# A change to a kernel

A Trainium2 kernel in Tile for eight cores. Each change is traced through the code before it is run; then its result is given, and at the end why.

## The inputs

From the reference program:

~~~python
kernel_name = 'mk_vit_tower_postln_d1_tok_img256_r4_00addf'
~~~

The reference program's inputs, by name, type and shape, before any split over the cores:

~~~text
x: bfloat16 [4, 64, 128, 64]
L0_tok_W: bfloat16 [64, 1152]
L0_attn_Wq: bfloat16 [64, 64]
L0_attn_bq: bfloat16 [64]
L0_attn_Wk: bfloat16 [64, 64]
L0_attn_bk: bfloat16 [64]
L0_attn_Wv: bfloat16 [64, 64]
L0_attn_bv: bfloat16 [64]
L0_attn_Wo: bfloat16 [64, 64]
L0_attn_bo: bfloat16 [64]
L0_ffn_sW1: bfloat16 [64, 64]
L0_ffn_sb1: bfloat16 [64]
L0_ffn_sW2: bfloat16 [64, 128]
L0_ffn_sb2: bfloat16 [128]
L0_ffn_sW3: bfloat16 [128, 64]
L0_ffn_sb3: bfloat16 [64]
L0_ffn_eW1: bfloat16 [4, 64, 128]
L0_ffn_eb1: bfloat16 [4, 128]
L0_ffn_eW2: bfloat16 [4, 128, 64]
L0_ffn_eb2: bfloat16 [4, 64]
L0_ffn_eW3: bfloat16 [4, 64, 64]
L0_ffn_eb3: bfloat16 [4, 64]
L0_ffn_gW: bfloat16 [64, 4]
L0_ffn_gb: bfloat16 [4]
~~~

## The kernel

This version passes the check below.

~~~python
import numpy as np
import ml_dtypes
import concourse.bass as bass
from concourse import mybir
F32 = mybir.dt.float32
BF = mybir.dt.bfloat16
I32 = mybir.dt.int32
AF = mybir.ActivationFunctionType
OP = mybir.AluOpType
AX = mybir.AxisListType
ET = mybir.EngineType
GROUPS = [list(range(8))]
SAFE = int(np.float32((4 * 36) ** 2).view(np.int32))
NC = 939
def input_shard_spec():
    return {"x": (("core_a", "core_b"), None, None, "hbm")}
def _consts():
    c = np.zeros((128, NC), np.float32)
    c[:, 0:128] = np.eye(128)
    for q in range(2):
        r = slice(64 * q, 64 * q + 64)
        cen = np.eye(64) - 1.0 / 64
        c[r, 128 + 64 * q : 192 + 64 * q] = 1.0 / 64
        c[r, 256:320] = cen
        c[r, 320 + 64 * q : 384 + 64 * q] = cen
    f = np.arange(9)[:, None]
    l = np.arange(16)[None, :]
    ang = 2 * np.pi * f * l / 16
    d = np.concatenate([np.cos(ang), -np.sin(ang)], 0) / 4
    for g in range(4):
        c[18 * g : 18 * g + 18, 875 + 16 * g : 891 + 16 * g] = d
    for h in range(4):
        for e in range(16):
            c[16 * h + e, 464 + 256 * (h % 2) + 32 * h + e] = 1
            c[32 * h + e, 864 + h] = 1
        c[32 * h + 16 : 32 * h + 18, 873] = 1
        c[32 * h : 32 * h + 32, 869 + h % 2] = 1
    c[0:64, 592:656] = np.eye(64)
    c[0:64, 656:720] = np.eye(64)
    t = np.where(np.arange(4)[None, :] < np.arange(4)[:, None], -1e-37, 0.0)
    t[np.arange(4), np.arange(4)] = 3e38
    c[:, 848:864] = t.reshape(1, 16)
    return c.astype(ml_dtypes.bfloat16)
def kernel(tc, ins, outs):
    nc = tc.nc
    out = outs[0]
    x = ins["x"]
    g_ = lambda n: ins["L0_" + n][(slice(None),) * len(ins["L0_" + n].shape)]
    cdram = nc.inline_tensor(_consts(), name="vt_consts")
    with (
        tc.sbuf_pool(name="sb", bufs=1) as sb,
        tc.sbuf_pool(name="wk", bufs=2) as wk,
        tc.sbuf_pool(name="pt", bufs=4) as ptp,
        tc.psum_pool(name="psS", bufs=2) as psS,
        tc.psum_pool(name="psA", bufs=2) as psA,
        tc.psum_pool(name="psM", bufs=2) as psM,
        nc.allow_non_contiguous_dma(reason="small weight layouts"),
        nc.allow_low_precision(reason="bf16 operands"),
        tc.manual_schedule(engines={ET.PE, ET.Activation, ET.DVE, ET.Pool}),
    ):
        mm = nc.tensor.matmul
        nc.scalar.preload_act_table_set("natural_log_exp_and_others")
        Wt = sb.tile([128, 16, 64], BF, name="Wt")
        wr = g_("tok_W").rearrange("(g o) (r c) -> g r o c", g=4, c=64)
        xt = sb.tile([128, 72, 32], BF, name="xt")
        cst = sb.tile([128, NC], BF, name="cst")
        wq = sb.tile([64, 3, 64], BF, name="wq")
        bcol = sb.tile([64, 4], BF, name="bcol")
        col = lambda nm: g_(nm).rearrange("(c u) -> c u", u=1)
        bvb = sb.tile([128, 64], BF, name="bvb")
        for g in range(4):
            (nc.sync, nc.scalar)[g % 2].dma_start(out=Wt[18 * g : 18 * g + 18], in_=wr[g])
        dft = cst[0:72, 875:939]
        nc.gpsimd.dma_start(out=dft, in_=cdram[0:72, 875:939])
        nc.gpsimd.dma_start(out=cst[0:64, 464:848], in_=cdram[0:64, 464:848])
        nc.gpsimd.dma_start(out=wq[:, 0], in_=g_("attn_Wq")[:, :])
        nc.gpsimd.dma_start(out=wq[:, 1], in_=g_("attn_Wk")[:, :])
        nc.gpsimd.dma_start(out=bcol[:, 2:3], in_=col("attn_bo"))
        nc.gpsimd.dma_start(out=cst[:, 848:875], in_=cdram[:, 848:875])
        for g in range(2):
            nc.sync.dma_start(out=xt[64 * g : 64 * g + 64, 0:64, :], in_=x[0, :, 64 * g : 64 * g + 64, :])
        nc.sync.dma_start(out=bcol[:, 0:1], in_=col("attn_bq"))
        nc.sync.dma_start(out=bcol[:, 1:2], in_=col("attn_bk"))
        nc.sync.dma_start(out=wq[:, 2], in_=g_("attn_Wv")[:, :])
        nc.gpsimd.dma_start(out=bvb[:], in_=g_("attn_bv").partition_broadcast(128))
        nc.sync.dma_start(out=cst[:, 0:448], in_=cdram[:, 0:448])
        warm = sb.tile([128, 512], BF, name="warm")
        nc.vector.memset(warm[:], 0.0)
        ident = cst[:, 0:128]
        VAR = cst[:, 128:256]
        CEN = cst[:, 256:320]
        CENB = cst[:, 320:448]
        EH = [cst[0:64, 464 + 256 * i : 592 + 256 * i] for i in range(2)]
        E2 = cst[0:64, 592:720]
        EYE = cst[0:64, 592:656]
        TIE = cst[:, 848:864]
        SEL = cst[:, 864:868]
        eps = sb.tile([128, 1], F32, name="eps")
        nc.vector.memset(eps[:], 1e-5)
        ones = sb.tile([128, 128], BF, name="ones")
        nc.vector.memset(ones[:], 0.0)
        nc.vector.memset(ones[0:1], 1.0)
        pid = nc.vector.partition_id()
        pair, other = pid // 2, (pid + 1) % 2
        U = [sb.tile([128, 8, 32], BF, name=f"U{b}") for b in range(2)]
        wo = sb.tile([64, 4, 32], BF, name="wo")
        nc.gpsimd.memset(wo[:], 0.0)
        V = [sb.tile([128, 2, 2, 4, 32], BF, name=f"V{s}") for s in range(2)]
        for s in range(2):
            nc.gpsimd.memset(V[s][:], 1.0)
        nc.sync.dma_start(out=wo[:, :, 0:16], in_=g_("attn_Wo").rearrange("o (h d) -> o h d", h=4))
        gW = sb.tile([128, 2, 2, 4], BF, name="gW")
        eW1 = sb.tile([128, 2, 4, 128], BF, name="eW1")
        sW1 = sb.tile([128, 2, 64], BF, name="sW1")
        sW2 = sb.tile([128, 2, 128], BF, name="sW2")
        W3 = sb.tile([128, 5, 64], BF, name="W3")
        gb = sb.tile([128, 2, 2, 4], BF, name="gb")
        b1r = sb.tile([4, 128], BF, name="b1r")
        b2r = sb.tile([2, 128], BF, name="b2r")
        sb2r = sb.tile([1, 128], BF, name="sb2r")
        b3 = sb.tile([1, 6, 64], BF, name="b3")
        eW2 = sb.tile([128, 4, 64], BF, name="eW2")
        for t in (W3, gW, gb, eW1, sW1, sW2, *U):
            nc.gpsimd.memset(t[:], 0.0)
        lo, hi = slice(0, 64), slice(64, 128)
        for e in range(2):
            nc.sync.dma_start(
                out=W3[64 * e : 64 * e + 64, e:4:2, :], in_=g_("ffn_eW3").rearrange("(p e) h o -> e h p o", p=2)[e]
            )
        nc.sync.dma_start(out=W3[:, 4, :], in_=g_("ffn_sW3")[:, :])
        nc.sync.dma_start(out=b3[:, 0:4, :], in_=g_("ffn_eb3").rearrange("(u e) o -> u e o", u=1))
        nc.sync.dma_start(out=b3[:, 4, :], in_=g_("ffn_sb3").rearrange("(u e) -> u e", u=1))
        nc.sync.dma_start(out=gW[lo, 0, 0, :], in_=g_("ffn_gW")[:, :])
        nc.sync.dma_start(out=gb[0:1, 0, 0, :], in_=g_("ffn_gb").rearrange("(u e) -> u e", u=1))
        nc.sync.dma_start(out=eW1[lo, 0], in_=g_("ffn_eW1").rearrange("e f h -> f e h"))
        nc.sync.dma_start(out=sW1[lo, 0, :], in_=g_("ffn_sW1")[:, :])
        nc.sync.dma_start(out=bcol[:, 3:4], in_=col("ffn_sb1"))
        nc.sync.dma_start(out=b1r[:], in_=g_("ffn_eb1"))
        nc.sync.dma_start(out=b2r[:], in_=g_("ffn_eb2").rearrange("(p e) h -> p (e h)", p=2))
        nc.sync.dma_start(out=sb2r[:], in_=g_("ffn_sb2").rearrange("(u e) -> u e", u=1))
        nc.sync.dma_start(out=eW2[:], in_=g_("ffn_eW2").rearrange("e h g -> h e g"))
        nc.sync.dma_start(out=sW2[lo, 0, :], in_=g_("ffn_sW2")[:, :])
        pwarm = psS.tile([128, 2, 512], F32, name="S")
        def fill(k, n=512, dst=None):
            for _ in range(k):
                mm(dst or pwarm[:, 0, 0:n], lhsT=warm[:, 0:128], rhs=warm[:, 0:n], start=True, stop=True)
        fill(6)
        fill(1, 256)
        Weff = sb.tile([128, 16, 64], BF, name="Weff")
        pT = psS.tile([128, 2, 512], F32, name="S")
        ph = [psA.tile([128, 512], F32, name="acc") for g in range(2)]
        pw = [psM.tile([128, 512], F32, name="m")[:] for _ in range(2)] + [ph[1][:, 128:512]]
        parts = ((0, 5), (5, 10), (10, 16))
        for k, (o0, o1) in enumerate(parts):
            for oo in range(o0, o1):
                for d in range(2):
                    mm(
                        pw[k][64 * d : 64 * d + 64, (oo - o0) * 64 : (oo - o0) * 64 + 64],
                        lhsT=Wt[0:72, oo, :],
                        rhs=dft,
                        start=True,
                        stop=True,
                    )
        wv_out = Weff[:].rearrange("p l (g o) -> p o g l", g=4)
        for k, (o0, o1) in enumerate(parts):
            src = pw[k][:, 0 : 64 * (o1 - o0)].rearrange("p (o g l) -> p o g l", g=4, l=16)
            (nc.scalar.copy, nc.vector.tensor_copy)[k % 2](wv_out[:, o0:o1], src)
        fill(1)
        for q in range(2):
            r = slice(64 * q, 64 * q + 64)
            for i in range(2):
                mm(pT[r, 0, 128 * i : 128 * i + 128], lhsT=wq[:, 0], rhs=EH[i], start=True, stop=True)
            for i in range(2):
                mm(pT[r, 0, 256:384], lhsT=wq[:, 1], rhs=EH[i], start=i == 0, stop=i == 1)
        WT = sb.tile([128, 512], BF, name="WT")
        bqk = sb.tile([128, 4], F32, name="bqk")
        msk = sb.tile([128, 2], F32, name="msk")
        nc.scalar.copy(WT[:, 0:384], pT[:, 0, 0:384])
        nc.vector.tensor_copy(xt[0:64, 64:72, :], xt[64:128, 0:8, :])
        nc.vector.tensor_copy(xt[64:128, 64:72, :], xt[64:128, 63:64, :].to_broadcast([64, 8, 32]))
        for l in range(16):
            for q in range(2):
                for g in range(2):
                    t0 = l + 8 * q
                    mm(
                        ph[g][64 * q : 64 * q + 64, 0:128],
                        lhsT=Weff[64 * g : 64 * g + 64, l, :],
                        rhs=xt[64 * g : 64 * g + 64, t0 : t0 + 49 : 16, :],
                        start=l == 0,
                        stop=l == 15,
                    )
        for q in range(2):
            mm(pT[64 * q : 64 * q + 64, 0, 384:448], lhsT=wq[:, 2], rhs=EYE, start=True, stop=True)
        for i in range(2):
            mm(pT[:, 0, 448 + i : 449 + i], lhsT=EH[i], rhs=bcol[:, 0:1], start=True, stop=True)
        for i in range(2):
            mm(pT[:, 0, 450:451], lhsT=EH[i], rhs=bcol[:, 1:2], start=i == 0, stop=i == 1)
        mm(pT[:, 0, 451:452], lhsT=E2, rhs=bcol[:, 2:3], start=True, stop=True)
        WqT = [WT[:, 0:128], WT[:, 128:256]]
        WkT, WvT, WoT = WT[:, 256:384], WT[:, 384:448], WT[:, 448:512]
        fill(1, 512, pT[:, 1, :])
        hc = sb.tile([128, 32, 2, 4], BF, name="hc")
        hr = sb.tile([128, 32, 2, 4], BF, name="hr")
        for g in range(2):
            src = ph[g][:, 0:128].rearrange("p (m v) -> p m v", m=4)
            nc.vector.tensor_scalar(hc[:, :, g].rearrange("p v m -> p m v"), src, 1e4, -1e4, OP.min, OP.max)
        nc.vector.tensor_tensor(bqk[:], pT[:, 0, 448:452], cst[:, 871:875], OP.add)
        nc.vector.tensor_copy(WvT, pT[:, 0, 384:448])
        hcf = hc[:].rearrange("p v g m -> p (v g m)")
        hrf = hr[:].rearrange("p v g m -> p (v g m)")
        hall = sb.tile([128, 8, 256], BF, name="hall")
        with tc.collective(replica_groups=GROUPS, shared_outs=[hall[:]], sems=1) as cc:
            (recv,) = cc.sems
            inc = cc.remote_dma_broadcast_einops(hall[:], hcf, remote_sem=recv, repeat="R p f -> S p R f")
            cc.wait_inc(recv, inc, acquire=[hall[:]])
        QT = sb.tile([128, 2, 2, 2, 128], BF, name="QT")
        KT = [sb.tile([128, 2, 2, 128], BF, name=f"KT{s}") for s in range(2)]
        def project(w, h, tile_view):
            for q in range(2):
                mm(tile_view(q), lhsT=w[64 * q : 64 * q + 64, :], rhs=h[64 * q : 64 * q + 64, :], start=True, stop=True)
        acc = [None, None]
        pq = psS.tile([128, 2, 512], F32, name="S")
        pk = [psM.tile([128, 256], F32, name="m") for q in range(2)]
        for i in range(2):
            project(WqT[i], hcf[:, 0:128], lambda q: pq[:, q, 128 * i : 128 * i + 128])
        project(WkT, hcf, lambda q: pk[q][:])
        def queries_b():
            pb = [psM.tile([128, 2, 128], F32, name="m") for q in range(2)]
            for i in range(2):
                project(WqT[i], hcf[:, 128:256], lambda q: pb[q][:, i])
            for q in range(2):
                nc.vector.tensor_tensor(
                    QT[:, :, 1, q, :], pb[q][:], bqk[:, 0:2].unsqueeze(2).to_broadcast([128, 2, 128]), OP.add
                )
        def evac_k(s, q, src, kb=slice(0, 2)):
            nc.vector.tensor_scalar(
                KT[s][:, kb, q, :], src.rearrange("p (b t) -> p b t", b=2)[:, kb], bqk[:, 2:3], None, OP.add
            )
        evac_k(0, 0, pk[0][:], slice(0, 1))
        nc.scalar.activation(QT[:, 0, 0], pq[:, :, 0:128], AF.Identity, bias=bqk[:, 0:1])
        nc.scalar.activation(QT[:, 1, 0], pq[:, :, 128:256], AF.Identity, bias=bqk[:, 1:2])
        for g in range(2):
            src = ph[g][:, 0:128].rearrange("p (m v) -> p m v", m=4)
            nc.vector.tensor_scalar(hr[:, :, g].rearrange("p v m -> p m v"), src, bqk[:, 3:4], None, OP.add)
        acc[0] = psA.tile([128, 512], F32, name="acc")
        evac_k(0, 0, pk[0][:], slice(1, 2))
        def project_v(s, h):
            pv = [psM.tile([128, 2, 64], F32, name="m") for q in range(2)]
            for q in range(2):
                for b in range(2):
                    r = slice(64 * q, 64 * q + 64)
                    mm(pv[q][:, b], lhsT=h[r, b * 128 : b * 128 + 128], rhs=WvT[r, :], start=True, stop=True)
            for q in range(2):
                nc.vector.tensor_tensor(
                    V[s][:, q, :, :, 0:16],
                    pv[q][:].rearrange("p b (h d) -> p b h d", h=4),
                    bvb[:].rearrange("p (h d) -> p h d", h=4).unsqueeze(1).to_broadcast([128, 2, 4, 16]),
                    OP.add,
                )
        def scores(S, b, s, q, kb, i):
            for j in range(2):
                r = slice(64 * j, 64 * j + 64)
                mm(
                    S[:, j, i * 256 : i * 256 + 256],
                    lhsT=KT[s][r, kb, q, :],
                    rhs=QT[r, i, b].rearrange("p q t -> p (q t)"),
                    start=True,
                    stop=True,
                )
        def av(acc, P, s, q, kb, heads, first, last):
            for h in heads:
                mm(
                    acc[32 * h : 32 * h + 32, 0:256],
                    lhsT=V[s][:, q, kb, h, :],
                    rhs=P[:, h // 2, (h % 2) * 256 : (h % 2) * 256 + 256],
                    start=first,
                    stop=last,
                )
        TILES = [(s, q, kb) for s in range(2) for q in range(2) for kb in range(2)]
        def new_s(b, t):
            S = psS.tile([128, 2, 512], F32, name="S")
            scores(S, b, *TILES[t], 0)
            return S
        def do_exp(S, between=None):
            P = ptp.tile([128, 2, 512], BF, name="P")
            if between == "pieces":
                for i in range(2):
                    for j in range(2):
                        c = slice(256 * i, 256 * i + 256)
                        nc.scalar.activation(P[:, j, c], S[:, j, c], AF.Exp, scale=0.25)
                return P
            for c in (slice(0, 256), slice(256, 512)) if between else (slice(0, 512),):
                nc.scalar.activation(P[:, :, c], S[:, :, c], AF.Exp, scale=0.25)
                if between:
                    between.pop(0)()
            return P
        flat = out.rearrange("b t o -> (b t o)").rearrange("(r b p f) -> b p r f", r=8, b=2, p=64)
        class Tail:
            def __init__(self, b, A):
                self.b, self.A, self.last = b, A, b == 1
                self.h1 = [wk.tile([128, 2, 256], BF, name=f"h1{p}") for p in range(2)]
                self.h2 = [wk.tile([128, 256], BF, name=f"h2{p}") for p in range(2)]
                self.m1, self.m2, self.m3 = {}, {}, {}
                self.T = wk.tile([128, 8, 32], F32, name="T")
                self.rec = wk.tile([128, 8], F32, name="rec")
                self.aT = wk.tile([128, 256], BF, name="aT")
                self.prod = [wk.tile([128, 4, 64], BF, name=f"prod{q}") for q in range(2)]
            def small(self, name, shape=(128, 2, 4), dt=F32):
                if not hasattr(self, name):
                    setattr(self, name, wk.tile(list(shape), dt, name=name))
                return getattr(self, name)
            def turn(self):
                nc.vector.transpose(self.T[:].rearrange("p k r -> p (k r)"), self.A[:, 0:256])
            def norm(self, fill=None):
                b = self.b
                fill = fill or [lambda: None] * 4
                T, rec, aT = self.T, self.rec, self.aT
                fill[0]()
                nc.vector.reciprocal(rec[:], T[:, :, 16])
                fill[1]()
                nc.vector.tensor_tensor(
                    U[b][:, :, 0:16], T[:, :, 0:16], rec[:].unsqueeze(2).to_broadcast([128, 8, 16]), OP.mult
                )
                fill[2]()
                nc.vector.transpose(aT[:], U[b][:].rearrange("p k r -> p (k r)"))
                fill[3]()
            def zr(self):
                for q in range(2):
                    r = slice(64 * q, 64 * q + 64)
                    res = hrf[r, self.b * 128 : self.b * 128 + 128]
                    mm(self.A[r, 256:384], lhsT=CEN[r, :], rhs=res, start=True, stop=False)
            def z(self, fill=lambda: None):
                A = self.A
                for q in range(2):
                    r = slice(64 * q, 64 * q + 64)
                    mm(A[r, 256:384], lhsT=WoT, rhs=self.aT[:, q * 128 : q * 128 + 128], start=False, stop=True)
                sq = self.small("sq", (128, 128), BF)
                if self.last:
                    self.zs = A[:, 256:384]
                    nc.scalar.activation(sq[:], self.zs, AF.Square)
                else:
                    zs = self.small("zs", (128, 128), BF)
                    nc.vector.tensor_copy(zs[:], A[:, 256:384])
                    nc.vector.tensor_tensor(sq[:], zs[:], zs[:], OP.mult)
                fill()
            def var(self):
                self.vr = self.big(128) if self.last else self.A[:, 384:512]
                mm(self.vr, lhsT=VAR, rhs=self.sq[:], start=True, stop=True)
            def ln(self):
                nc.scalar.activation(self.small("lnv", (128, 128))[:], self.vr, AF.Ln, bias=eps[:])
            def rs1(self, fill=lambda: None):
                rstd = self.small("rstd", (128, 128), BF)
                nc.scalar.activation(rstd[:], self.lnv[:], AF.Exp, scale=-0.5)
                self.small("yT", (128, 128), BF)
                fill()
                nc.vector.tensor_tensor(self.yT[:], self.zs if self.last else self.zs[:], rstd[:], OP.mult)
            def logits(self):
                lg = self.A[:, 0:16]
                mm(lg, lhsT=ones[:], rhs=gb[:].rearrange("p s q e -> p (s q e)"), start=True, stop=False)
                mm(lg, lhsT=self.yT[:], rhs=gW[:].rearrange("p s q e -> p (s q e)"), start=False, stop=True)
            def big(self, shape):
                return psS.tile([128, 2, 512], F32, name="S")[:, 0, 0:shape]
            def l1(self, k):
                p, e = k // 2, k % 2
                if not self.last:
                    if e == 0:
                        m1 = psM.tile([128, 2, 256], F32, name="m")
                        self.m1[2 * p], self.m1[2 * p + 1] = m1[:, 0], m1[:, 1]
                else:
                    self.m1[k] = psM.tile([128, 256], F32, name="m")[:] if k < 2 else self.big(256)
                for q in range(2):
                    mm(self.m1[k][:, 128 * q : 128 * q + 128], lhsT=eW1[:, q, k, :], rhs=self.yT[:], start=True, stop=True)
            def ls1(self):
                self.s1 = self.A[:, 128:256]
                mm(self.s1, lhsT=sW1[:].rearrange("p q h -> p (q h)"), rhs=self.yT[:], start=True, stop=True)
            def relu(self, eng, dst, src, col):
                if eng is nc.scalar:
                    nc.scalar.activation(dst, src, AF.Relu, bias=b12[:, col : col + 1])
                else:
                    nc.vector.tensor_scalar(dst, src, b12[:, col : col + 1], 0.0, OP.add, OP.max)
            def e1(self, eng, k):
                self.relu(eng, self.h1[k // 2][:, k % 2], self.m1[k], k)
            def es1(self, eng):
                self.small("sh1", (128, 128), BF)
                self.relu(eng, self.sh1[:], self.s1, 7)
            def g1(self):
                A = self.A
                lgs, nmx = self.small("lgs"), self.small("nmx", (128, 2))
                nc.vector.tensor_copy(lgs[:], A[:, 0:8].rearrange("p (q e) -> p q e", q=2))
                nc.vector.tensor_reduce(nmx[:], A[:, 8:16].rearrange("p (q e) -> p q e", q=2), AX.X, OP.min)
                nc.vector.tensor_tensor(self.small("t1")[:], lgs[:], bc(nmx), OP.add)
            def gex(self):
                nc.scalar.activation(self.small("ex")[:], self.t1[:], AF.Exp)
            def g2(self):
                lgs = self.lgs
                dl = self.small("dl", (128, 2, 4, 4))
                nc.vector.tensor_tensor(
                    dl[:],
                    lgs[:].unsqueeze(2).to_broadcast([128, 2, 4, 4]),
                    lgs[:].unsqueeze(3).to_broadcast([128, 2, 4, 4]),
                    OP.subtract,
                )
            def g3(self):
                def f0():
                    nc.vector.tensor_reduce(self.small("sm", (128, 2))[:], self.ex[:], AX.X, OP.add)
                def f1():
                    bt = self.small("bt", (128, 2, 16))
                    nc.vector.tensor_tensor(
                        bt[:],
                        self.dl[:].rearrange("p q a b -> p q (a b)"),
                        TIE.unsqueeze(1).to_broadcast([128, 2, 16]),
                        OP.is_gt,
                    )
                def f2():
                    nc.vector.reciprocal(self.small("rs", (128, 2))[:], self.sm[:])
                def f3():
                    nc.vector.tensor_reduce(
                        self.small("rk")[:], self.bt[:].rearrange("p q (a b) -> p q a b", a=4), AX.X, OP.add
                    )
                def f4():
                    nc.vector.scalar_tensor_tensor(self.small("t2")[:], self.ex[:], -1.0, bc(self.rs), OP.add, OP.mult)
                return [f0, f1, f2, f3, f4]
            def geu(self):
                nc.scalar.activation(self.small("eu")[:], self.t2[:], AF.Exp)
            def g4(self):
                def f0():
                    nc.vector.scalar_tensor_tensor(
                        self.small("us")[:], self.rk[:], 2.0, self.eu[:], OP.is_lt, OP.mult
                    )
                def f1():
                    nc.vector.tensor_reduce(self.small("s2", (128, 2))[:], self.us[:], AX.X, OP.add)
                def f2():
                    nc.vector.reciprocal(self.small("r2", (128, 2))[:], self.s2[:])
                def f3():
                    nc.vector.tensor_tensor(self.small("wg")[:], self.us[:], bc(self.r2), OP.mult)
                return [f0, f1, f2, f3]
            def l2(self, p):
                self.m2[p] = psM.tile([128, 256], F32, name="m")[:]
                for e in range(2):
                    mm(
                        self.m2[p][64 * e : 64 * e + 64],
                        lhsT=eW2[:, 2 * p + e, :],
                        rhs=self.h1[p][:, e],
                        start=True,
                        stop=True,
                    )
            def ls2(self):
                self.ms = self.big(256) if self.last else self.A[:, 0:256]
                for q in range(2):
                    mm(self.ms[:, 128 * q : 128 * q + 128], lhsT=sW2[:, q, :], rhs=self.sh1[:], start=True, stop=True)
            def e2(self, eng, p):
                self.relu(eng, self.h2[p][:], self.m2[p], 4 + p)
            def es2(self, eng):
                self.sh2 = wk.tile([128, 256], BF, name="sh2")
                self.relu(eng, self.sh2[:], self.ms, 6)
            def l3(self, q):
                m3 = psM.tile([128, 256], F32, name="m")[:]
                mm(m3, lhsT=ones[:], rhs=b3c[:, 0:4].rearrange("p e f -> p (e f)"), start=True, stop=False)
                for p in range(2):
                    mm(
                        m3[:, 128 * p : 128 * p + 128],
                        lhsT=self.h2[p][:, q * 128 : q * 128 + 128],
                        rhs=W3c[:, 2 * p : 2 * p + 2].rearrange("p e f -> p (e f)"),
                        start=False,
                        stop=p == 1,
                    )
                self.m3[q] = m3.rearrange("p (e f) -> p e f", e=4)
            def l3_part(self, q, p):
                pair = slice(2 * p, 2 * p + 2)
                if p == 1:
                    m3 = self.big(128) if q == 1 else psM.tile([128, 128], F32, name="m")[:]
                elif q == 0:
                    self.m30 = psM.tile([128, 256], F32, name="m")[:]
                if p == 0:
                    m3 = self.m30[:, 128 * q : 128 * q + 128]
                mm(m3, lhsT=ones[:], rhs=b3c[:, pair].rearrange("p e f -> p (e f)"), start=True, stop=False)
                mm(
                    m3,
                    lhsT=self.h2[p][:, q * 128 : q * 128 + 128],
                    rhs=W3c[:, pair].rearrange("p e f -> p (e f)"),
                    start=False,
                    stop=True,
                )
                self.m3[q, p] = m3.rearrange("p (e f) -> p e f", e=2)
            def gate(self, eng, q, p=None):
                es = slice(0, 4) if p is None else slice(2 * p, 2 * p + 2)
                src = self.m3[q] if p is None else self.m3[q, p]
                if eng is nc.scalar:
                    for k, e in enumerate(range(es.start, es.stop)):
                        nc.scalar.activation(self.prod[q][:, e], src[:, k], AF.Copy, scale=self.wg[:, q, e : e + 1])
                else:
                    n = es.stop - es.start
                    nc.vector.tensor_tensor(
                        self.prod[q][:, es], src, self.wg[:, q, es].unsqueeze(2).to_broadcast([128, n, 64]), OP.mult
                    )
            def z2a(self, q):
                if self.last and q == 1:
                    self.z2 = {0: self.z2[0], 1: self.big(64)}
                elif q == 0:
                    self.z2 = {k: self.A[:, 256 + 64 * k : 320 + 64 * k] for k in range(2)}
                mm(self.z2[q], lhsT=ones[:], rhs=b3c[:, 4 + q], start=True, stop=False)
                mm(self.z2[q], lhsT=self.yT[:], rhs=CENB[:, 64 * q : 64 * q + 64], start=False, stop=False)
                mm(self.z2[q], lhsT=self.sh2[:, q * 128 : q * 128 + 128], rhs=W3c[:, 4], start=False, stop=False)
            def z2p(self, q, e0=0, e1=4, stop=True):
                for e in range(e0, e1):
                    mm(self.z2[q], lhsT=ident, rhs=self.prod[q][:, e], start=False, stop=stop and e == e1 - 1)
            def fin1(self, qs=range(2)):
                ss = self.small("ss", (128, 2))
                for q in qs:
                    junk = self.small(f"junk{q}", (128, 64))
                    nc.scalar.activation(junk[:], self.z2[q], AF.Square, scale=0.125, accum_out=ss[:, q : q + 1])
            def fin2a(self):
                nc.scalar.activation(self.small("l2_", (128, 2))[:], self.ss[:], AF.Ln, bias=eps[:])
            def fin2b(self):
                nc.scalar.activation(self.small("rd", (128, 2))[:], self.l2_[:], AF.Exp, scale=-0.5)
            def fin3(self):
                mine = wk.tile([128, 2, 64], BF, name="mine")
                def scale(q):
                    src = self.z2[q]
                    if q == 0:
                        nc.scalar.activation(mine[:, q], src, AF.Copy, scale=self.rd[:, q : q + 1])
                    else:
                        nc.vector.tensor_scalar(mine[:, q], src, self.rd[:, q : q + 1], None, OP.mult)
                def both():
                    src = self.A[:, 256:384].rearrange("p (q o) -> p q o", q=2)
                    nc.vector.tensor_tensor(mine[:], src, self.rd[:].unsqueeze(2).to_broadcast([128, 2, 64]), OP.mult)
                def send():
                    n = 2 if self.last else 1
                    w = 64 // n
                    every = [wk.tile([w, 8, 256], BF, name=f"every{k}") for k in range(n)]
                    with tc.collective(replica_groups=GROUPS, shared_outs=[e[:] for e in every], sems=n) as cc:
                        incs = [
                            cc.remote_dma_broadcast_einops(
                                every[k][:],
                                mine[2 * w * k : 2 * w * k + 2 * w].rearrange("p q f -> p (q f)"),
                                remote_sem=cc.sems[k],
                                repeat="R (p i) f -> S p R (i f)",
                                sizes={"i": 2},
                            )
                            for k in range(n)
                        ]
                        for k in range(n):
                            cc.wait_inc(cc.sems[k], incs[k], acquire=[every[k][:]])
                    self.every = every
                def store():
                    n = len(self.every)
                    w = 64 // n
                    for k in range(n):
                        eng = (nc.sync, nc.scalar)[k] if self.last else nc.scalar
                        eng.dma_start(out=flat[self.b][w * k : w * k + w], in_=self.every[k][:])
                self.store = store
                return [lambda: scale(0), lambda: scale(1), send] if self.last else [both, send]
        bc = lambda t: t[:].unsqueeze(2).to_broadcast([128, 2, 4])
        GUARD = 10
        hooks = {}
        mid = {}
        pre_exp = {}
        pre_new = {}
        between = {0: "pieces"}
        queue = [(b, t) for b in range(2) for t in range(8)]
        S = {}
        P = {}
        def new_tile(n):
            S[n] = new_s(*queue[n])
            scores(S[n], queue[n][0], *TILES[queue[n][1]], 1)
        def sums(n):
            b, t = queue[n]
            av(acc[b], P[n], *TILES[t], range(4), t == 0, t == 7)
            if t != 7 and n != 5:
                mm(acc[b][0:32, 0:256], lhsT=warm[:, 0:32], rhs=warm[:, 0:256], start=False, stop=False)
        def run(pre):
            new_tile(0)
            new_tile(1)
            pre()
            for n in range(16):
                b, t = queue[n]
                for f in pre_exp.get(n, ()):
                    f()
                P[n] = do_exp(S[n], between.get(n))
                if acc[b] is None:
                    acc[b] = psA.tile([128, 512], F32, name="acc")
                for f in pre_new.get(n, ()):
                    f()
                if n + 2 < 16 and n not in (GUARD - 1, GUARD):
                    new_tile(n + 2)
                for f in mid.get(n, ()):
                    f()
                if n != GUARD - 1:
                    sums(n)
                for f in hooks.get(n, ()):
                    f()
        hp = sb.tile([128, 256], BF, name="hp")
        def partner_k():
            nc.vector.tensor_copy(
                hp[:],
                hall[:]
                .rearrange("p (b s) f -> p b s f", s=2)[:, bass.ds(pair, 1), bass.ds(other, 1), :]
                .rearrange("p a b f -> p (a b f)"),
            )
            pk1 = [psM.tile([128, 256], F32, name="m") for q in range(2)]
            project(WkT, hp[:], lambda q: pk1[q][:])
            for q in range(2):
                evac_k(1, q, pk1[q][:])
        sqs = [sb.tile([128, 4, 128], BF, name=f"sqs{k}") for k in range(4)]
        def squares(k, src, eng=nc.vector):
            v = src.rearrange("p b q t -> p (b q) t")
            eng.tensor_tensor(sqs[k][:], v, v, OP.mult)
        nrm = sb.tile([128, 2, 4], BF, name="nrm")
        mxr = sb.tile([4, 2], BF, name="mxr")
        prm = sb.tile([1, 1], F32, name="prm")
        pn = []
        def check1():
            pn.append(psM.tile([128, 512], F32, name="m"))
            for blk in range(4):
                for i in range(2):
                    mm(pn[0][:, 4 * blk : 4 * blk + 4], lhsT=sqs[2 * i][:, blk], rhs=SEL, start=i == 0, stop=i == 1)
            for k in range(2):
                for blk in range(4):
                    c = 16 + 4 * (4 * k + blk)
                    mm(pn[0][:, c : c + 4], lhsT=sqs[2 * k + 1][:, blk], rhs=SEL, start=True, stop=True)
            nc.vector.tensor_reduce(nrm[:, 0], pn[0][:, 0:16].rearrange("p (t h) -> p h t", h=4), AX.X, OP.max)
            nc.vector.tensor_reduce(nrm[:, 1], pn[0][:, 16:48].rearrange("p (t h) -> p h t", h=4), AX.X, OP.max)
        def check2():
            for a in range(2):
                mm(pn[0][0:4, 64 + 128 * a : 192 + 128 * a], lhsT=nrm[:, a], rhs=ident, start=True, stop=True)
            nc.vector.tensor_reduce(mxr[:], pn[0][0:4, 64:320].rearrange("p (a t) -> p a t", a=2), AX.X, OP.max)
        def check3():
            mm(pn[0][0:1, 320:321], lhsT=mxr[:, 0:1], rhs=mxr[:, 1:2], start=True, stop=True)
            nc.vector.tensor_copy(prm[:], pn[0][0:1, 320:321])
        b12 = sb.tile([128, 8], F32, name="b12")
        W3c = sb.tile([128, 5, 64], BF, name="W3c")
        b3c = sb.tile([128, 6, 64], BF, name="b3c")
        def ffn_prep():
            pb = psM.tile([128, 8], F32, name="m")
            mm(pb[:, 0:4], lhsT=b1r[:], rhs=ident[0:4, 0:4], start=True, stop=True)
            mm(pb[:, 4:6], lhsT=b2r[:], rhs=ident[0:2, 0:2], start=True, stop=True)
            mm(pb[:, 6:7], lhsT=sb2r[:], rhs=ones[0:1, 0:1], start=True, stop=True)
            mm(pb[:, 7:8], lhsT=E2, rhs=bcol[:, 3:4], start=True, stop=True)
            nc.vector.tensor_copy(b12[:], pb[:])
        def centre(src, dst, n, p):
            half = src[:]
            w = 64
            while w > 1:
                w //= 2
                nxt = sb.tile([p, n, w], F32, name=f"cen{n}_{w}")
                nc.gpsimd.tensor_tensor(nxt[:], half[:, :, 0:w], half[:, :, w : 2 * w], OP.add)
                half = nxt[:]
            mean = sb.tile([p, n, 1], F32, name=f"mean{n}")
            nc.gpsimd.tensor_scalar(mean[:], half, -1.0 / 64, None, OP.mult)
            nc.gpsimd.tensor_tensor(dst[0:p], src[:], mean[:].to_broadcast([p, n, 64]), OP.add)
        def pool_prep():
            nc.gpsimd.tensor_copy(gW[hi, 0, 1], gW[lo, 0, 0])
            nc.gpsimd.tensor_scalar(gW[:, 1], gW[:, 0], -1.0, None, OP.mult)
            nc.gpsimd.tensor_copy(gb[:, 0, 1], gb[:, 0, 0])
            nc.gpsimd.tensor_scalar(gb[:, 1], gb[:, 0], -1.0, None, OP.mult)
            nc.gpsimd.tensor_copy(eW1[hi, 1], eW1[lo, 0])
            nc.gpsimd.tensor_copy(sW1[hi, 1], sW1[lo, 0])
            nc.gpsimd.tensor_copy(sW2[hi, 1], sW2[lo, 0])
            nc.gpsimd.tensor_copy(b3[:, 5], b3[:, 4])
            nc.gpsimd.memset(b3c[:], 0.0)
            centre(b3, b3c, 6, 1)
        def fallback():
            for b in range(2):
                for q2 in range(2):
                    mxp = wk.tile([128, 4, 2, 2], F32, name="fmx")
                    for s in range(2):
                        for h in range(4):
                            f = psM.tile([128, 512], F32, name="m")
                            r = slice(64 * (h // 2), 64 * (h // 2) + 64)
                            mm(
                                f[:],
                                lhsT=QT[r, h % 2, b, q2, :],
                                rhs=KT[s][r].rearrange("p b q t -> p (b q t)"),
                                start=True,
                                stop=True,
                            )
                            nc.vector.tensor_reduce(mxp[:, h, s], f[:].rearrange("p (b c) -> p b c", b=2), AX.X, OP.max)
                    mx = wk.tile([128, 4], F32, name="fm")
                    nc.vector.tensor_reduce(mx[:], mxp[:].rearrange("p h s u -> p h (s u)"), AX.X, OP.max)
                    hi = wk.tile([128, 4, 32], BF, name="fhi")
                    nc.vector.memset(hi[:], 0.0)
                    nc.vector.tensor_scalar(hi[:, :, 16], mx[:], -1.0, None, OP.mult)
                    nc.vector.scalar_tensor_tensor(hi[:, :, 17], mx[:], -1.0, hi[:, :, 16], OP.mult, OP.subtract)
                    f = psM.tile([128, 128], F32, name="m")
                    mm(f[:], lhsT=hi[:].rearrange("p h e -> p (h e)"), rhs=ident, start=True, stop=True)
                    for i in range(2):
                        nc.vector.scalar_tensor_tensor(
                            QT[:, i, b, q2], f[:], msk[:, i : i + 1], QT[:, i, b, q2], OP.mult, OP.add
                        )
            def exp_tile(p, b, t):
                s, q, kb = TILES[t]
                for j in range(2):
                    f = psM.tile([128, 512], F32, name="m")
                    r = slice(64 * j, 64 * j + 64)
                    mm(f[:], lhsT=KT[s][r, kb, q, :], rhs=QT[r, :, b].rearrange("p i q t -> p i (q t)"), start=True, stop=True)
                    nc.scalar.activation(p[:, j], f[:], AF.Exp, scale=0.25)
            for h in range(4):
                mm(acc[1][32 * h : 32 * h + 32, 0:256], lhsT=warm[:, 0:32], rhs=warm[:, 0:256], start=False, stop=True)
            for n in range(GUARD - 1):
                b, t = queue[n]
                p = wk.tile([128, 2, 512], BF, name="fP")
                exp_tile(p, b, t)
                av(acc[b], p, *TILES[t], range(4), t == 0, t == 7)
            for n in (GUARD - 1, GUARD):
                exp_tile(P[n], *queue[n])
            ta[0].turn()
        def first():
            evac_k(0, 1, pk[1][:])
            nc.vector.tensor_copy(msk[:], cst[:, 869:871])
            project_v(0, hcf)
            fill(6, 128, acc[0][:, 256:384])
        def out_weights():
            po = psM.tile([128, 64], F32, name="m")
            mm(po[:], lhsT=wo[:].rearrange("p a b -> p (a b)"), rhs=CEN[0:64, :], start=True, stop=True)
            nc.vector.tensor_copy(WoT, po[:])
        ok = []
        def load_flag():
            ok.append(nc.values_load(prm[:].bitcast(I32), engines=[ET.PE, ET.Activation, ET.DVE], min_val=0, max_val=2**31 - 1))
        def guard():
            with tc.If(ok[0] > SAFE):
                fallback()
        V_, A_ = nc.vector, nc.scalar
        hooks[0] = [lambda: squares(1, KT[0][:], nc.gpsimd), lambda: centre(W3, W3c, 5, 128)]
        mid[0] = [partner_k]
        hooks[1] = [queries_b, lambda: squares(3, KT[1][:])]
        mid[3] = [lambda: project_v(1, hp[:])]
        hooks[3] = [lambda: squares(2, QT[:, 1]), lambda: squares(0, QT[:, 0]), pool_prep]
        mid[5] = [check1]
        mid[6] = [check2]
        hooks[6] = [out_weights]
        mid[7] = [check3]
        pre_new[GUARD] = [
            load_flag,
            guard,
            lambda: ta[0].norm(),
            lambda: new_tile(GUARD + 1),
            lambda: ta[0].zr(),
            lambda: ta[0].z(),
            lambda: new_tile(GUARD + 2),
            lambda: sums(GUARD - 1),
        ]
        ta = []
        def begin():
            ta.append(Tail(0, acc[0]))
            ta[0].turn()
        hooks[7] = [begin]
        hooks[11] = [ffn_prep]
        def l1_first():
            a = ta[0]
            a.logits()
            a.g1()
            for k in range(2):
                a.l1(k)
            a.e1(V_, 0)
            a.g2()
            a.e1(V_, 1)
        def l1_second():
            a = ta[0]
            for k in range(2, 4):
                a.l1(k)
            a.ls1()
            a.e1(V_, 2)
            a.e1(V_, 3)
        mid[10] = [lambda: ta[0].var()]
        between[12] = [lambda: ta[0].ln(), lambda: ta[0].rs1()]
        mid[12] = [l1_first]
        mid[13] = [l1_second]
        run(first)
        a, t = ta[0], Tail(1, acc[1])
        room = psS.tile([128, 2, 512], F32, name="S")
        def warm_up(k, n=512):
            for _ in range(k):
                mm(room[:, 0, 0:n], lhsT=warm[:, 0:128], rhs=warm[:, 0:n], start=True, stop=True)
        def seq(*fs):
            def go():
                for f in fs:
                    f()
            return go
        a.gex()
        a.es1(A_)
        w = a.g3()
        w[0]()
        w[2]()
        a.l2(0)
        a.l2(1)
        a.ls2()
        a.e2(A_, 0)
        warm_up(2)
        t.turn()
        t.norm([w[1], w[4], w[3], lambda: None])
        t.zr()
        a.e2(A_, 1)
        a.geu()
        a.es2(A_)
        a.l3(0)
        w = a.g4()
        for f in w[:3]:
            f()
        t.z(w[3])
        a.l3(1)
        t.var()
        warm_up(1)
        t.ln()
        a.gate(V_, 0)
        a.gate(V_, 1)
        t.rs1()
        for q in range(2):
            a.z2a(q)
            a.z2p(q)
        a.fin1()
        t.logits()
        t.l1(0)
        t.g1()
        a.fin2a()
        t.e1(A_, 0)
        t.l1(2)
        t.e1(V_, 2)
        t.l1(1)
        t.l1(3)
        t.gex()
        t.e1(A_, 1)
        w = t.g3()
        w[0]()
        t.g2()
        w[2]()
        w[1]()
        w[4]()
        t.ls1()
        m = a.fin3()
        w[3]()
        t.e1(A_, 3)
        t.es1(V_)
        a.fin2b()
        t.geu()
        t.l2(0)
        t.e2(A_, 0)
        w = t.g4()
        w[0]()
        m[0]()
        w[1]()
        t.l2(1)
        t.e2(A_, 1)
        w[2]()
        t.ls2()
        t.es2(A_)
        w[3]()
        m[1]()
        for q in range(2):
            t.l3_part(q, 0)
        t.l3_part(1, 1)
        t.l3_part(0, 1)
        t.gate(V_, 0, 0)
        t.gate(V_, 0, 1)
        t.gate(A_, 1, 1)
        t.gate(V_, 1, 0)
        t.z2a(0)
        t.z2a(1)
        t.z2p(0)
        t.z2p(1, 2, 4, stop=False)
        t.z2p(1, 0, 2)
        t.fin1()
        t.fin2a()
        t.fin2b()
        w = t.fin3()
        w[0]()
        a.store()
        w[1]()
        w[2]()
        t.store()
~~~

## The check

Each version is built for the chip and then run in the instruction-level simulator with its race detector on. The run must end, and the outputs must be finite and agree with the reference within bounds. A version can fail by a data race, a semaphore race, a deadlock, NaN or inf, wrong values, a read of memory that it has not written, or a refusal by the build. The simulator fills memory that was never written with NaN and refuses most reads of bytes that still belong to an earlier tile. Tile gives a tile its slot at its first write; tiles of one tag take their slots in the order in which the code first writes them, while other ready work may be reordered; a deadlock over slots is found when the kernel is built.

## Change 1, to the kernel above

~~~diff
--- before.py
+++ after.py
@@ -509,10 +509,8 @@
                 for q in qs:
                     junk = self.small(f"junk{q}", (128, 64))
                     nc.scalar.activation(junk[:], self.z2[q], AF.Square, scale=0.125, accum_out=ss[:, q : q + 1])
-            def fin2a(self):
-                nc.scalar.activation(self.small("l2_", (128, 2))[:], self.ss[:], AF.Ln, bias=eps[:])
-            def fin2b(self):
-                nc.scalar.activation(self.small("rd", (128, 2))[:], self.l2_[:], AF.Exp, scale=-0.5)
+            def fin2(self):
+                nc.gpsimd.tensor_scalar(self.small("rd", (128, 2))[:], self.ss[:], 1e-5, -0.5, OP.add, OP.pow)
             def fin3(self):
                 mine = wk.tile([128, 2, 64], BF, name="mine")
                 def scale(q):
@@ -811,7 +809,7 @@
         t.logits()
         t.l1(0)
         t.g1()
-        a.fin2a()
+        a.fin2()
         t.e1(A_, 0)
         t.l1(2)
         t.e1(V_, 2)
@@ -830,7 +828,6 @@
         w[3]()
         t.e1(A_, 3)
         t.es1(V_)
-        a.fin2b()
         t.geu()
         t.l2(0)
         t.e2(A_, 0)
@@ -859,8 +856,7 @@
         t.z2p(1, 2, 4, stop=False)
         t.z2p(1, 0, 2)
         t.fin1()
-        t.fin2a()
-        t.fin2b()
+        t.fin2()
         w = t.fin3()
         w[0]()
         a.store()
~~~

### Trace

1. The diff, hunk by hunk.
   - Class `Tail`: `fin2a` (ACT Ln, tag `l2_`) and `fin2b` (ACT Exp, tag `rd`) become `fin2`, one Pool `tensor_scalar` from `ss` [128,2] F32 to `rd` [128,2] F32, with immediates 1e-5 and -0.5. Tag `l2_` disappears from `wk`.
   - After `t.g1()`: `a.fin2a()` becomes `a.fin2()`.
   - After `t.es1(V_)`: `a.fin2b()` is removed.
   - After `t.fin1()`: `t.fin2a()` and `t.fin2b()` become `t.fin2()`.
   - No PSUM tile, explicit semaphore or shape changes.

2. Is any old name still called? The calls were `a.fin2a`, `a.fin2b`, `t.fin2a` and `t.fin2b`; all four are replaced or removed. `l2_` was read only inside `fin2b`, and the gate uses `t2`, `eu`, `r2`. No attribute is missing.

3. Is the value the same? Old: exp(-0.5·ln(ss + 1e-5)), with `eps` memset to 1e-5. New: (ss + 1e-5)^-0.5, applied in the order `OP.add`, `OP.pow`. `fin1` uses `scale=0.125` under Square, so `ss` is sum(z²)/64, a variance and never negative. The base is at least 1e-5, so the result is at most about 316. At ss = 1 both give about 1.0. No NaN or inf arises, and the difference is at the rounding level of Ln/Exp, below the bf16 rounding of `mine`.

4. Are the operands legal for Pool? `ss` and `rd` come from `wk`, an SBUF pool. The Trainium skill's PSUM page states that GpSimd cannot touch PSUM; neither operand is there. Dtypes are F32 in and out, start partition 0, 128 partitions, two elements each. `nc.gpsimd.tensor_scalar(mean[:], half, -1.0 / 64, None, OP.mult)` shows the instruction form on Pool. Whether `OP.pow` is accepted on Pool is not stated by the Trainium skill, and no printed line uses it. This remains the residual doubt; nothing printed rules against it.

5. Who writes `ss` before it is read? `fin1` loops q = 0, 1 and writes `accum_out=ss[:, q : q + 1]`, covering both columns. For `a`, `a.fin1()` precedes `t.logits()`, `t.l1(0)`, `t.g1()` and then `a.fin2()`. For `t`, `t.fin1()` stands directly before `t.fin2()`. The read is ACT to Pool; Tile tracks that RAW dependency and emits the wait. Both columns are written under the same handle `self.ss`.

6. Who reads `rd`? For `a`, `both` on DVE reads `self.rd[:]` in `m[0]()`, long after `a.fin2()`. For `t`, `scale(0)` on ACT and `scale(1)` on DVE read columns 0 and 1. `small` sets the attribute `rd` when `fin2` is traced, before either use. Each is a tracked Pool-to-ACT or Pool-to-DVE edge.

7. Slots: `wk` has `bufs=2`. `rd` is first written once by `a` and once by `t`, two slots for two tiles, so neither waits for a release. Space falls with `l2_`.

8. Can Pool's fixed order deadlock? `ET.Pool` is in `manual_schedule`. Earlier Pool work is `squares(1, ...)`, `centre(W3, ...)` and `pool_prep`, all in `run`, none depending on the tail. `a.fin2` waits only on ACT `fin1`. The engine that issues the sends and runs `cc.wait_inc` is not printed. Suppose it is Pool: `a`'s send follows `a.fin2` and needs `mine`, hence `rd`, anyway. `t.fin2` would then sit behind `a`'s receive wait, which needs every core's `a` send; no such send depends on `t.fin2`. No cycle forms. The guard's `load_flag` lists PE, ACT and DVE, and `fin2` lies outside that `If`.

9. Did the removed ACT instructions order something in PSUM? `a.fin1` reads `A[:, 256:384]` on ACT; `both` reads the same bank on DVE. Colliding reads are an error by the PSUM page. The order remains: ACT Square → `ss` → Pool → `rd` → DVE. For `t`, `z2[0]` is in A and `z2[1]` in a `big(64)` tile, so `scale(0)` and `scale(1)` use different banks, and each still follows `fin1` through `rd`. No bank order is lost.

10. Are neighbours on ACT disturbed? After `t.g1`, ACT goes to `t.e1(A_, 0)`; after `t.fin1`, ACT goes to `scale(0)`, which waits for `rd`. Ln is still used by `ln()` and Exp by the gates, both in the preloaded set. Pool may contend with DVE for the shared ports, but this costs time only.

11. Weighing: no race, slot cycle or unwritten read was found, and the formula is equal. The riskiest new access is Pool's read of `ss`, closed by the two `accum_out` columns of `fin1` and Tile's cross-engine wait. The remaining risk is a build refusal of `OP.pow` on Pool, unsupported by any printed rule. The forecast is a pass.

Verdict before the run: it passes the check (chance of passing: 86 in 100).

### Result

The version was refused by the build.

~~~text
AssertionError: tensor_scalar on nc.gpsimd: op0=add and op1=pow must each be one of bypass, add, subtract, mult, max, min, is_equal, is_gt, is_ge, is_le, is_lt, the Pool engine's TENSOR_SCALAR op set (neuron-cc: NCC_IXCG966 "Instruction engine check failed (Pool)"; a bit-vector op pair is a Vector-engine-only form there, NCC_IBIR766). not_equal and the bit-vector ops run on nc.vector.tensor_scalar; divide, pow, mod and abs_max on neither engine's tensor_scalar
~~~

## Trying a fix

The message refuses `tensor_scalar on nc.gpsimd` for `op1=pow`; `op0=add` is in its Pool list. The one line with that pair is in `fin2`, put there by change 1 for `fin2a` and `fin2b`; steps 4 and 11 had left this open. Moving it to `nc.vector` would not help, since pow is said to be on neither engine's tensor_scalar. Both `a.fin2()` and `t.fin2()` trace the line; no other printed line uses `OP.pow`. A repair that stays on Pool, as change 1 meant, has to give (ss + 1e-5)^-0.5 there from allowed ops, keeping ACT free of the Ln and Exp. A first guess comes from the bit pattern, 1597463007 - bits/2, then two Newton steps y·(1.5 - 0.5·x·y²). Mending `fin2` itself leaves both calls and all readers of `rd` alone.

~~~diff
--- before.py
+++ after.py
@@ -511,5 +511,13 @@
                     nc.scalar.activation(junk[:], self.z2[q], AF.Square, scale=0.125, accum_out=ss[:, q : q + 1])
             def fin2(self):
-                nc.gpsimd.tensor_scalar(self.small("rd", (128, 2))[:], self.ss[:], 1e-5, -0.5, OP.add, OP.pow)
+                vx, nw, rd = self.small("vx", (128, 2)), self.small("nw", (128, 2)), self.small("rd", (128, 2))
+                nc.gpsimd.tensor_scalar(vx[:], self.ss[:], 1e-5, None, OP.add)
+                nc.gpsimd.tensor_scalar(nw[:], vx[:].bitcast(I32), -0.5, 1597463007.0, OP.mult, OP.add)
+                nc.gpsimd.tensor_copy(rd[:].bitcast(I32), nw[:])
+                for _ in range(2):
+                    nc.gpsimd.tensor_tensor(nw[:], rd[:], rd[:], OP.mult)
+                    nc.gpsimd.tensor_tensor(nw[:], nw[:], vx[:], OP.mult)
+                    nc.gpsimd.tensor_scalar(nw[:], nw[:], -0.5, 1.5, OP.mult, OP.add)
+                    nc.gpsimd.tensor_tensor(rd[:], rd[:], nw[:], OP.mult)
             def fin3(self):
                 mine = wk.tile([128, 2, 64], BF, name="mine")
~~~

Every `tensor_scalar` now uses only add and mult, both on the list. The guess is within about 3.5 percent; two Newton steps bring it to about 5e-6, far below the bf16 rounding of `mine`. `vx` and `nw` are two small tags with two slots for two tails, so no slot wait arises. The main risk is the int32 view: its fp32 conversion both ways must be accepted on Pool. The outcome is likely a pass. Chance of passing: 83 in 100.

The patched version passed the check.

The pass confirms that the two instructions with an int32 view and the two Newton steps are accepted by the build and that the values stay within bounds; the patched version was not run on a chip. The patch cures the fault for the check. It gives up the single instruction: each `fin2` now issues 11 on Pool, and the Ln and Exp of this value stay off ScalarE. The accuracy of the guess alone was not tested.

## Why change 1 failed

The build admits a Pool `tensor_scalar` only when both of its operators belong to a fixed set. The rule comes from the message; no printed line of the kernel states it. Before the change, `fin2a` and `fin2b` took this value with `AF.Ln` and `AF.Exp` activations on ScalarE, so no power was asked of Pool. Values, shapes and ordering play no part, because the build stops at the instruction itself.

On a chip. The build refuses this version, so no program exists and nothing reaches a chip.

The trace in hindsight. Step 4 asked the right question, whether `OP.pow` is accepted on Pool, and left it open; its only support was the form of the instruction in the line in `centre`, which uses `OP.mult` with `None` as second scalar and says nothing of pow. Step 11 then took the lack of a printed rule against it as a reason to expect acceptance, and its forecast of a pass was wrong.

The printed code gave a warning, though no proof: its `nc.gpsimd.tensor_scalar` calls use only `OP.mult`, no other line uses pow, and the passing kernel takes two ScalarE activations for this value. The exact set was not printed, so an open legality question should have lowered the chance well below 86. The formula in step 3 holds, but it does not bear on a refused operator; the patched version reaches the same value with add and mult.

Step 8 also supposed that `t.fin2` could sit on Pool behind a receive wait. By default `cc.wait_inc` executes nothing and holds no engine; later accesses to the `acquire=` buffers wait. The step's list of earlier Pool work also leaves out the `nc.gpsimd.memset` and `nc.gpsimd.dma_start` lines that stand before `run`; none of them depends on the tail. Its conclusion of no cycle is unaffected.

To carry over. When a change moves arithmetic to a Pool `tensor_scalar`, check each of its two operators against that engine's accepted set, not only the memory, dtype and shape of the operands. A call of the same instruction with `OP.mult` says nothing about `OP.pow`.
